# Rebalancing the prologue and the second layer norm: the last K/Q splits move to Pool, weight splits move earlier, stack loads are merged, and the norm is cut into three steps

A Trainium2 kernel in raw Bass, reviewed for correctness before it was run.

## The reference

~~~python
import numpy as np
import jax
import jax.numpy as jnp
def _softmax(x, axis=-1):
    return jax.nn.softmax(x, axis=axis)
def _gelu(x):
    return jax.nn.gelu(x, approximate=True)
def _silu(x):
    return jax.nn.silu(x)
def _sigmoid(x):
    return jax.nn.sigmoid(x)
def _layernorm(x, axis=-1, eps=1e-05):
    m = jnp.mean(x, axis=axis, keepdims=True)
    v = jnp.var(x, axis=axis, keepdims=True)
    return (x - m) / jnp.sqrt(v + eps)
def _scatter_add(tgt, idx, src, axis=0):
    return tgt.at[idx].add(src)
def _segment_sum(src, seg, n):
    return jax.ops.segment_sum(src, seg, n)
kernel_name = 'mk_xattn_ffn_d1_seqx_r4_ca4cc9'
def setup_inputs(seed: int=0):
    np.random.seed(seed)
    _w = jnp.asarray
    def _rec_inputs():
        import jax
        import jax.numpy as jnp
        _rk = jax.random.key(seed)
        x = -0.0002928 + 1 * jax.random.normal(jax.random.fold_in(_rk, 1), (2, 512, 256), jnp.float32)
        _lenS = 512 - jax.random.randint(jax.random.fold_in(_rk, 7), (2,), 0, max(1, 512 // 4) + 1, jnp.int32)
        _lenS2 = 1024 - jax.random.randint(jax.random.fold_in(_rk, 8), (2,), 0, max(1, 1024 // 4) + 1, jnp.int32)
        _ctx_1024P = jax.random.normal(jax.random.fold_in(_rk, 11), (2, 16, 256), jnp.float32)
        _ctx_1024c = jax.random.dirichlet(jax.random.fold_in(_rk, 511), 0.3 * jnp.ones((16,), jnp.float32), (2, 1024))
        _ctx_1024t = jnp.einsum('bsk,bkd->bsd', _ctx_1024c, _ctx_1024P)
        _ctx_1024t = _ctx_1024t * jax.lax.rsqrt(jnp.mean(jnp.square(_ctx_1024t)) + 1e-12) * 0.953939
        ctx_1024 = -1.39393e-06 + 0.999914 * (_ctx_1024t + 0.3 * jax.random.normal(jax.random.fold_in(_rk, 611), (2, 1024, 256), jnp.float32))
        return (x, ctx_1024)
    x, ctx_1024 = _rec_inputs()
    def _L0_xattn_setup():
        import jax, jax.numpy as jnp
        import numpy as np
        D_EMB = 256
        N_HEAD = 16
        D_K = D_EMB // N_HEAD
        def _heads(x):
            B, S, _ = x.shape
            return x.reshape(B, S, N_HEAD, D_K).transpose(0, 2, 1, 3)
        key = jax.random.key(seed)
        ks = jax.random.split(key, 11)
        B, S = (2, 512)
        s = 1.0 / np.sqrt(D_EMB)
        inp = {'Q': jax.random.normal(ks[0], (B, S, D_EMB), jnp.float32), 'K': jax.random.normal(ks[1], (B, S, D_EMB), jnp.float32), 'V': jax.random.normal(ks[2], (B, S, D_EMB), jnp.float32), 'W_Q': jax.random.normal(ks[3], (D_EMB, D_EMB), jnp.float32) * s, 'b_Q': jax.random.normal(ks[4], (D_EMB,), jnp.float32) * s, 'W_K': jax.random.normal(ks[5], (D_EMB, D_EMB), jnp.float32) * s, 'b_K': jax.random.normal(ks[6], (D_EMB,), jnp.float32) * s, 'W_V': jax.random.normal(ks[7], (D_EMB, D_EMB), jnp.float32) * s, 'b_V': jax.random.normal(ks[8], (D_EMB,), jnp.float32) * s, 'W_O': jax.random.normal(ks[9], (D_EMB, D_EMB), jnp.float32) * s, 'b_O': jax.random.normal(ks[10], (D_EMB,), jnp.float32) * s}
        return inp
    _L0_xattn_all = _L0_xattn_setup()
    _L0_xattn_in = {k: v for k, v in _L0_xattn_all.items() if k in ('W_Q', 'b_Q', 'W_K', 'b_K', 'W_V', 'b_V', 'W_O', 'b_O')}
    del _L0_xattn_all
    def _L0_ffn_setup():
        import jax, jax.numpy as jnp
        import numpy as np
        D_MODEL = 256
        H_SHARED = 512
        H_ROUTED = 256
        N_EXPERTS = 8
        TOP_K = 2
        key = jax.random.key(seed)
        ks = jax.random.split(key, 8)
        B, T = (2, 512)
        sc_d = 1.0 / np.sqrt(D_MODEL)
        sc_hs = 1.0 / np.sqrt(H_SHARED)
        sc_hr = 1.0 / np.sqrt(H_ROUTED)
        return {'x': jax.random.normal(ks[0], (B, T, D_MODEL), dtype=jnp.float32), 'router_w': jax.random.normal(ks[1], (N_EXPERTS, D_MODEL), dtype=jnp.float32) * sc_d, 'router_bias': jnp.zeros((N_EXPERTS,), dtype=jnp.float32), 'sw1': jax.random.normal(ks[2], (D_MODEL, H_SHARED), dtype=jnp.float32) * sc_d, 'sw3': jax.random.normal(ks[3], (D_MODEL, H_SHARED), dtype=jnp.float32) * sc_d, 'sw2': jax.random.normal(ks[4], (H_SHARED, D_MODEL), dtype=jnp.float32) * sc_hs, 'ew1': jax.random.normal(ks[5], (N_EXPERTS, D_MODEL, H_ROUTED), dtype=jnp.float32) * sc_d, 'ew2': jax.random.normal(ks[6], (N_EXPERTS, H_ROUTED, D_MODEL), dtype=jnp.float32) * sc_hr}
    _L0_ffn_all = _L0_ffn_setup()
    _L0_ffn_in = {k: v for k, v in _L0_ffn_all.items() if k in ('router_w', 'router_bias', 'sw1', 'sw3', 'sw2', 'ew1', 'ew2')}
    del _L0_ffn_all
    return {'x': x, 'ctx_1024': ctx_1024, 'L0_xattn_W_Q': _L0_xattn_in['W_Q'], 'L0_xattn_b_Q': _L0_xattn_in['b_Q'], 'L0_xattn_W_K': _L0_xattn_in['W_K'], 'L0_xattn_b_K': _L0_xattn_in['b_K'], 'L0_xattn_W_V': _L0_xattn_in['W_V'], 'L0_xattn_b_V': _L0_xattn_in['b_V'], 'L0_xattn_W_O': _L0_xattn_in['W_O'], 'L0_xattn_b_O': _L0_xattn_in['b_O'], 'L0_ffn_router_w': _L0_ffn_in['router_w'], 'L0_ffn_router_bias': _L0_ffn_in['router_bias'], 'L0_ffn_sw1': _L0_ffn_in['sw1'], 'L0_ffn_sw3': _L0_ffn_in['sw3'], 'L0_ffn_sw2': _L0_ffn_in['sw2'], 'L0_ffn_ew1': _L0_ffn_in['ew1'], 'L0_ffn_ew2': _L0_ffn_in['ew2']}
def reference(x, ctx_1024, L0_xattn_W_Q, L0_xattn_b_Q, L0_xattn_W_K, L0_xattn_b_K, L0_xattn_W_V, L0_xattn_b_V, L0_xattn_W_O, L0_xattn_b_O, L0_ffn_router_w, L0_ffn_router_bias, L0_ffn_sw1, L0_ffn_sw3, L0_ffn_sw2, L0_ffn_ew1, L0_ffn_ew2):
    import jax
    import jax.numpy as jnp
    def _L0_xattn_ref(Q, K, V, W_Q, b_Q, W_K, b_K, W_V, b_V, W_O, b_O):
        import jax, jax.numpy as jnp
        import numpy as np
        D_EMB = 256
        N_HEAD = 16
        D_K = D_EMB // N_HEAD
        def _heads(x):
            B, S, _ = x.shape
            return x.reshape(B, S, N_HEAD, D_K).transpose(0, 2, 1, 3)
        q = _heads(Q @ W_Q.T + b_Q)
        k = _heads(K @ W_K.T + b_K)
        v = _heads(V @ W_V.T + b_V)
        scale = 1.0 / jnp.sqrt(jnp.asarray(D_K, q.dtype))
        scores = jnp.einsum('bhqd,bhkd->bhqk', q, k) * scale
        probs = jax.nn.softmax(scores, axis=-1)
        attn = jnp.einsum('bhqk,bhkd->bhqd', probs, v)
        B, H, S, d = attn.shape
        attn = attn.transpose(0, 2, 1, 3).reshape(B, S, H * d)
        return attn @ W_O.T + b_O
    def _L0_ffn_ref(x, router_w, router_bias, sw1, sw3, sw2, ew1, ew2):
        import jax, jax.numpy as jnp
        import numpy as np
        D_MODEL = 256
        H_SHARED = 512
        H_ROUTED = 256
        N_EXPERTS = 8
        TOP_K = 2
        B, T, C = x.shape
        xf = x.reshape(-1, C)
        shared_out = jax.nn.silu(xf @ sw1) * (xf @ sw3) @ sw2
        s = jax.nn.sigmoid((xf @ router_w.T).astype(jnp.float32))
        sel_scores = s + router_bias.astype(jnp.float32)
        _, topk_idx = jax.lax.top_k(sel_scores, TOP_K)
        s_sel = jnp.take_along_axis(s, topk_idx, axis=1)
        denom = s_sel.sum(axis=1, keepdims=True)
        gates = jnp.where(denom > 1e-09, s_sel / (denom + 1e-09), 1.0 / TOP_K).astype(x.dtype)
        one_hot = jax.nn.one_hot(topk_idx, N_EXPERTS, dtype=x.dtype)
        comb = jnp.einsum('nke,nk->ne', one_hot, gates)
        h = jax.nn.gelu(jnp.einsum('nd,edh->neh', xf, ew1), approximate=False)
        y = jnp.einsum('neh,ehd->ned', h, ew2)
        routed_out = jnp.einsum('ned,ne->nd', y, comb)
        return (shared_out + routed_out).reshape(B, T, C)
    x = x + _L0_xattn_ref(_layernorm(x, axis=-1), ctx_1024, ctx_1024, L0_xattn_W_Q, L0_xattn_b_Q, L0_xattn_W_K, L0_xattn_b_K, L0_xattn_W_V, L0_xattn_b_V, L0_xattn_W_O, L0_xattn_b_O)
    x = x + _L0_ffn_ref(_layernorm(x, axis=-1), L0_ffn_router_w, L0_ffn_router_bias, L0_ffn_sw1, L0_ffn_sw3, L0_ffn_sw2, L0_ffn_ew1, L0_ffn_ew2)
    return x
_drawn_inputs = setup_inputs
def setup_inputs(seed=0):
    import zlib
    import numpy as np
    out = dict(_drawn_inputs(seed))
    spreads = {'L0_ffn_router_bias': (0.0, 0.1)}
    factors = {}
    for name, (base, spread) in spreads.items():
        noise = np.random.default_rng([zlib.crc32(name.encode()), seed]).standard_normal(out[name].shape)
        drawn = base * np.exp(spread * noise) if base else spread * noise
        out[name] = jnp.asarray(drawn.astype(out[name].dtype))
    for name, factor in factors.items():
        out[name] = (out[name] * factor).astype(out[name].dtype)
    return out
~~~

## The kernel before

This version passed the check below.

Parts that the change does not touch are left out, as marked.

~~~python
from contextlib import ExitStack
import concourse.bass as bass
from concourse import mybir
F32 = mybir.dt.float32
F32R = mybir.dt.float32r
BF16 = mybir.dt.bfloat16
ALU = mybir.AluOpType
ACT = mybir.ActivationFunctionType
AX = mybir.AxisListType
P = 128
B, S, T, D = 2, 512, 1024, 256
NH, DK = 16, 16
NE, HS = 8, 512
N = 512
KT = D // P
GH = 4
NG = B * NH // GH
HG = NH // GH
QT = S // P
KP = T // P // 2
UG = GH * KP
NU = NG * UG
LEAD = 22
TERMS = 6
KROWS = TERMS * DK
EPS = 1e-5
BF16_ONES = 1.0 + 2.0 ** -9 - 2.0 ** -16
SLOTS = 3
PR = 8
HR = 7
EW = 6
def xattn_ffn(nc, x, ctxT, wqT, wkT, wvT, woP, smalls, bias_rows, sw1, sw3, sw2, ew1, ew2, out):
    splits = [("w", 0), ("c", 0, 0), ("c", 0, 1), ("w", 1), ("w", 2), ("c", 1, 0), ("c", 1, 1)]
    jobs = [("T", 0, 0, 0), ("T", 0, 1, 0), ("K", 0, 0, 0), ("K", 0, 0, 1), ("Q", 0, 0, 0),
            ("K", 0, 1, 0), ("K", 0, 1, 1), ("Q", 0, 1, 0)] + [("V", 0, i, 0) for i in range(4)]
    jobs += [("T", 1, 0, 0), ("T", 1, 1, 0)]
    for m in range(2):
        jobs += [("K", 1, m, 0), ("K", 1, m, 1), ("Q", 1, m, 0)]
    jobs += [("V", 1, i, 0) for i in range(4)] + [("B", 0, 0, 0)]
    NJ = len(jobs)
    kq_jobs = [j for j in jobs if j[0] in "KQ"]
    kq_of = {j: c for c, j in enumerate(kq_jobs)}
    def job_frees(i, upto):
        return sum(1 for n in range(upto) if n % 4 == i)
    def around_unit(n):
        todo = []
        m = n + LEAD
        if m < NU:
            todo += [("max", m)]
        g1 = (m - UG - 2) // UG
        if (m - UG - 2) % UG == 0 and 0 < g1 < NG:
            todo += [("negmax", g1)]
        if n % 2 == 1 and n >= 5:
            q = n // 4 - 1
            if q < NU // 4:
                todo += [("pv", q, (n % 4) // 2)]
        g, r = n // UG - 1, n % UG
        if 0 <= g < NG:
            if r == 3:
                todo += [("evac", g)]
            if r == 5:
                todo += [("recip", g)]
            if g < NG - 1:
                if r == 9:
                    todo += [("sums", g)]
                if r == 11:
                    todo += [("norm", g)]
                if r == 14 and g % HG == HG - 1:
                    todo += [("oproj", g // HG)]
        if n == 6 * UG + 2:
            todo += [("ln2", 0)]
        if n == 6 * UG + 8:
            todo += [("xpose2", 0)]
        if n == 6 * UG + 13:
            todo += [("router", 0)]
        return todo
    steps = [("stats", 0), ("split", 0), ("rstd", 0), ("split", 1), ("norm1", 0), ("split", 2), ("split", 3)]
    steps += [("job", 0), ("job", 1), ("job", 2), ("mid", 0), ("mid", 1), ("job", 3), ("mid", 2), ("job", 4)]
    steps += [("stats", 1), ("mid", 3), ("rstd", 1), ("job", 5), ("mid", 4), ("norm1", 1), ("job", 6), ("split", 4)]
    steps += [("mid", 5), ("ones", 0), ("job", 7), ("split", 5), ("mid", 6), ("split", 6), ("mid", 7), ("ones", 1)]
    m = 0
    for n in range(8, NJ):
        steps.append(("job", n))
        if m < UG and n >= 11:
            steps.append(("max", m))
            m += 1
        if n > 8:
            steps.append(("mid", n - 1))
    steps += [("mid", NJ - 1), ("clear",), ("wo",), ("ones", 2)] + [("max", i) for i in range(m, UG)]
    steps += [("negmax", 0)] + [("max", m) for m in range(UG, LEAD)]
    for n in range(NU + 6):
        if n < NU:
            steps.append(("unit", n))
        steps += around_unit(n)
    pairs = [(tb, k) for tb in range(2) for k in range(4 + NE)]
    steps += [("h", 0), ("h", 1), ("sums", NG - 1), ("norm", NG - 1), ("h", 2), ("h", 3), ("oproj", 1)]
    for p in range(4, len(pairs)):
        tb, k = pairs[p]
        if p == 6:
            steps.append(("ln2", 1))
        steps.append(("h", p))
        if p == 8:
            steps += [("xpose2", 1)]
        if p == 9:
            steps += [("router", 1)]
        if k == 4:
            steps.append(("y", tb * (NE + 1)))
        elif k > 4:
            steps.append(("y", tb * (NE + 1) + k - 4))
        elif k == 0:
            steps.append(("y", tb * (NE + 1) - 1))
    steps.append(("y", 2 * (NE + 1) - 1))
    ring_at = {}
    for st in steps:
        if st[0] in ("max", "negmax", "sums", "oproj", "xpose2", "router", "y"):
            ring_at[st] = len(ring_at)
    def y_of_entry(i):
        tb, k = i // (4 + 2 * NE), i % (4 + 2 * NE)
# ... lines 119 to 122 left out
    NSW = 6
    NCH = NSW + 2 * 2 * NE
    sw_src = [sw1[0:P, :], sw1[P:D, :], sw3[0:P, :], sw3[P:D, :],
              sw2[0:2 * P, :].rearrange("(k p) n -> p k n", p=P), sw2[2 * P:, :].rearrange("(k p) n -> p k n", p=P)]
    EARLY = NSW + EW
# ... lines 128 to 132 left out
    with ExitStack() as ctx:
        def sb(name, shape, dt):
            return ctx.enter_context(nc.sbuf_tensor(name, shape, dt))
        def sem(name):
            return ctx.enter_context(nc.semaphore(name))
        psum = ctx.enter_context(nc.psum_tensor("psum", [P, 8, N], F32))
# ... lines 139 to 142 left out
        SWH = sb("SWH", [P, NSW, 1024], F32R)
        WH = sb("WH", [P, 10, N], F32R)
        XT = sb("XT", [P, 8, N], F32R)
        PB = sb("PB", [P, PR, 2 * N], F32)
        VA = sb("VA", [P, B, 8, NH, DK + 1], F32)
        QS = [sb(f"QS{i}", [P, GH, S], BF16) for i in range(SLOTS)]
        KS = [sb(f"KS{i}", [P, GH, T], BF16) for i in range(SLOTS)]
        RAW = sb("RAW", [P, 2, N], F32)
        TMP = sb("TMP", [P, 4, N], F32)
        PARTS = sb("PARTS", [P, 2, 3, N], BF16)
# ... lines 153 to 185 left out
        WK, WQ, WV = 0, 1, 2
# ... lines 187 to 189 left out
        U, RC, RU = TMP[:, 0, :], TMP[:, 1, :], TMP[:, 3, :]
# ... lines 191 to 196 left out
        qs_d = nc.dram_tensor("qs_d", (B, 2, 3, 2, DK, GH, S), BF16, kind="Internal").ap()
        ks_d = nc.dram_tensor("ks_d", (B, 2, 3, 2, DK, GH, T), BF16, kind="Internal").ap()
# ... lines 199 to 205 left out
        const_step = sem("const_step")
        ones = sem("ones")
        acc_zero = sem("acc_zero")
        var_ready = sem("var_ready")
        std_ready = sem("std_ready")
        dve_chain = sem("dve_chain")
        xn_ready = sem("xn_ready")
        split_hi = sem("split_hi")
        w_lo = sem("w_lo")
        ctx_lo = sem("ctx_lo")
        pool_split = sem("pool_split")
        pool_chain = sem("pool_chain")
        jobs_done = sem("jobs_done")
        job_free = [sem(f"job_free{i}") for i in range(4)]
        xt_hi = sem("xt_hi")
        kq_hi = sem("kq_hi")
        kq_mid = sem("kq_mid")
        kq_split = sem("kq_split")
        kq_stored = [sem(f"kq_stored{c}") for c in range(len(kq_jobs))]
        stk_loaded = [sem(f"stk_loaded{i}") for i in range(SLOTS)]
        bias_loaded = [sem(f"bias_loaded{i}") for i in range(2)]
        ring_full = sem("ring_full")
        ring_empty = sem("ring_empty")
        negm_ready = sem("negm_ready")
        scores_done = sem("scores_done")
        exp_done = sem("exp_done")
        pv_done = sem("pv_done")
        u_ready = sem("u_ready")
        a_hi = sem("a_hi")
        a_lo = sem("a_lo")
        bo_added = sem("bo_added")
        wraw_loaded = [sem(f"wraw_loaded{i}") for i in range(2)]
# ... lines 238 to 251 left out
        def ring_bank(st, i=0):
            return bank[4 + 2 * (ring_at[st] % 2) + i]
        def kq_count(b, m):
            return 3 * (2 * b + m)
        @block.sync
        def _(sp):
            cT = ctxT.rearrange("(k p) t -> p k t", p=P)
            xt = x.rearrange("(t p) d -> p t d", p=P)
            sp.dma_start(x_sb[:, 0:4, :], xt[:, 0:4, :]).then_inc(ld_x[0], 16)
            sp.dma_start(wraw[:, WK], wkT.rearrange("(k p) n -> p k n", p=P)).then_inc(ld_w[WK], 16)
            for tb in range(2):
                sp.dma_start(craw[:, :, tb * N:(tb + 1) * N], cT[:, :, tb * N:(tb + 1) * N]).then_inc(ld_ctx[tb], 16)
            sp.dma_start(wraw[:, WQ], wqT.rearrange("(k p) n -> p k n", p=P)).then_inc(ld_w[WQ], 16)
            sp.dma_start(small[:, :], smalls).then_inc(ld_small, 16)
            sp.dma_start(x_sb[:, 4:8, :], xt[:, 4:8, :]).then_inc(ld_x[1], 16)
            sp.dma_start(wraw[:, WV], wvT.rearrange("(k p) n -> p k n", p=P)).then_inc(ld_w[WV], 16)
            sp.dma_start(craw[:, :, T:], cT[:, :, T:]).then_inc(ld_ctx[2], 16)
            sp.dma_start(woraw, woP).then_inc(ld_wo, 16)
            sp.dma_start(rows[:, :], bias_rows.rearrange("(a n) -> a n", a=1).broadcast_to([P, D + NE]))\
              .then_inc(ld_rows, 16)
            def load_stack(g, which="KQ"):
                b, hg, s = g // HG, g % HG, g % SLOTS
                if hg % 2 == 0:
                    for kind, first, last in (("K", 0, 2), ("Q", 2, 3)):
                        for c in range(kq_count(b, hg // 2) + first, kq_count(b, hg // 2) + last):
                            if kind in which:
                                sp.wait_ge(kq_stored[c], 16)
                if g == 2:
                    sp.wait_ge(jobs_done, jobs.index(("T", 1, 1, 0)) + 1)
                if g >= SLOTS:
                    sp.wait_ge(scores_done, 2 * UG * (g - SLOTS + 1))
                row = 0
                for n in (3, 2, 1):
                    rows = slice(row, row + n * DK)
                    if "K" in which:
                        sp.dma_start(KS[s][rows, :, :].rearrange("r j t -> r (j t)"),
                                     ks_d[b, hg // 2, 0:n, hg % 2].rearrange("p d j t -> p d (j t)"))\
                            .then_inc(stk_loaded[s], 16)
                    if "Q" in which:
                        sp.dma_start(QS[s][rows, :, :].rearrange("r j t -> r (j t)"),
                                     qs_d[b, hg // 2, 3 - n:4 - n, hg % 2].rearrange("o d j t -> o d (j t)")
                                     .broadcast_to([n, DK, GH * S])).then_inc(stk_loaded[s], 16)
                    row += n * DK
            def load_bias(g):
                sp.wait_ge(ring_empty, ring_at[("negmax", g)] + 1)
                for c in range(2):
                    sp.dma_start(QS[g % SLOTS][KROWS + c:KROWS + c + 1, :, :],
                                 nrow[GH * c:GH * c + GH, g % 2, :]).then_inc(bias_loaded[g % 2], 16)
            def load_chunk(c):
                if c == 0:
                    sp.wait_ge(kq_stored[11], 16)
                if c >= 2:
                    sp.wait_ge(w_split, c - 1)
                dst = RAW[:, c % 2, :]
                if c >= 4:
                    dst = dst.rearrange("p (k n) -> p k n", k=2)
                sp.dma_start(dst, chunk_src(c)).then_inc(wraw_loaded[c % 2], 16)
            for c, (kind, b, m, tb) in enumerate(kq_jobs):
                sp.wait_ge(kq_split, c + 1)
                dst = qs_d[b, m] if kind == "Q" else ks_d[b, m, :, :, :, :, tb * N:(tb + 1) * N]
                sp.dma_start(dst.rearrange("p l d j t -> (l d j) p t"), parts[c % 3])\
                    .then_inc(kq_stored[c], 16)
                if c == 1:
                    load_stack(0, "K")
                if c == 2:
                    load_stack(0, "Q")
                if c == 4:
                    load_stack(1)
                if c == 8:
                    load_stack(2)
            load_bias(0)
            for g in range(NG):
                if g + 1 < NG:
                    load_bias(g + 1)
                if g + SLOTS < NG:
                    load_stack(g + SLOTS)
                sp.wait_ge(u_ready, g + 1)
                sp.dma_start(sums16[:, :], U[DK::32, :]).then_inc(su_loaded, 16)
                sp.wait_ge(su_recip, g + 1)
                sp.dma_start(RU[DK::32, :], rsum16[:, :]).then_inc(ru_loaded, 16)
                for c in range(2 * g, min(2 * g + 2, EARLY)):
                    load_chunk(c)
            for c in range(EARLY, NCH):
                load_chunk(c)
            for tb in range(2):
                sp.wait_ge(ring_empty, ring_at[("y", (tb + 1) * (NE + 1) - 1)] + 1)
                sp.dma_start(out.rearrange("(t p) d -> p t d", p=P)[:, 4 * tb:4 * tb + 4, :],
                             x_sb[:, 4 * tb:4 * tb + 4, :]).then_inc(stored, 16)
            sp.wait_ge(stored, 32)
        @block.gpsimd
        def _(pool):
# ... lines 343 to 349 left out
            sv = sel[:, :].rearrange("p (a i) -> p a i", a=4)
            pool.affine_select(out=sv, in_=sv, compare_op=ALU.not_equal, fill=1.0, base=-DK,
                               pattern=[[-32, 4], [0, 32]], channel_multiplier=1).then_inc(consts, 1)
            pool.memset(RU, 0.0).then_inc(ru_zero, 1)
            pool.memset(VA[:, :, :, :, DK:DK + 1], 1.0).then_inc(consts, 1)
            for e in range(NE):
                pool.memset(desc[:, e:e + 1], float(NE - e)).then_inc(consts, 1)
            thirds = 0
            for st in steps:
                if st[0] == "split" and splits[st[1]][0] == "c":
                    _, b, tb = splits[st[1]]
                    c0 = b * T + tb * N
                    pool.wait_ge(split_hi, st[1] + 1)
                    pool.tensor_tensor(ctx_hl[1][:, :, c0:c0 + N], craw[:, :, c0:c0 + N],
                                       raw(ctx_hl[0][:, :, c0:c0 + N]), ALU.subtract).then_inc(ctx_lo, 1)
                    lows = 2 * b + tb + 1
                elif st[0] == "mid" and jobs[st[1]][0] in "KQ":
                    c = kq_of[jobs[st[1]]]
                    pool.wait_ge(kq_mid, c + 1)
                    pool.tensor_tensor(parts[c % 3][:, 2, :], TMP[:, c % 3, :], parts[c % 3][:, 1, :], ALU.subtract)\
                        .then_inc(kq_split, 1)
                    thirds += 1
                elif st[0] == "ones":
                    pool.wait_ge(consts, 3 + 1 + NE)
                    pool.wait_ge(kq_split, thirds)
                    pool.wait_ge(ctx_lo, lows)
                    if st[1] == 2:
                        pool.wait_ge(pool_split, 2)
                        pool.wait_ge(jobs_done, jobs.index(("T", 1, 1, 0)) + 1)
                    pool.memset(KS[st[1]][KROWS:KROWS + 2, :, :].bitcast(F32), BF16_ONES).then_inc(ones, 1)
                    pool.wait_ge(ones, st[1] + 1)
                elif st[0] == "wo":
                    pool.wait_ge(ld_small, 16)
                    pool.tensor_scalar(rw[:, 0], rw_raw, 1.0, 1.0, ALU.mult, ALU.mult).then_inc(pool_chain, 1)
                    pool.wait_ge(ld_wo, 16)
                    pool.tensor_scalar(wo_hl[0], woraw, 1.0, 1.0, ALU.mult, ALU.mult).then_inc(pool_chain, 1)
                    pool.wait_ge(pool_chain, 2)
                    pool.tensor_tensor(rw[:, 1], rw_raw, raw(rw[:, 0]), ALU.subtract).then_inc(pool_split, 1)
                    pool.tensor_tensor(wo_hl[1], woraw, raw(wo_hl[0]), ALU.subtract).then_inc(pool_split, 1)
            pool.wait_ge(xn_ready, 8)
            pool.wait_ge(job_free[(NJ - 1) % 4], job_frees((NJ - 1) % 4, NJ))
            for t in range(8):
                pool.tensor_tensor(x_sb[:, t, :], x_sb[:, t, :], bo_sb[:, :], ALU.add).then_inc(bo_added, 1)
            def split_chunk(c):
# ... lines 394 to 396 left out
                else:
                    s = (c - NSW) % EW
                    hi, lo = R1[:, s, 0:N], R1[:, s, N:]
                    if c == NSW:
                        pool.wait_ge(jobs_done, NJ)
                    if c >= EARLY:
                        q = (c - EARLY) // 2
                        pool.wait_ge(ring_full, ring_at[("y", q // NE * (NE + 1) + 1 + q % NE)] + 1)
                pool.tensor_scalar(hi, RAW[:, c % 2, :], 1.0, 1.0, ALU.mult, ALU.mult).then_inc(pool_chain, 1)
                pool.wait_ge(pool_chain, 3 + c)
                pool.tensor_tensor(lo, RAW[:, c % 2, :], raw(hi), ALU.subtract).then_inc(w_split, 1)
            for g in range(NG):
                for c in range(2 * g, min(2 * g + 2, EARLY)):
                    split_chunk(c)
                pool.wait_ge(a_hi, g + 1)
                pool.tensor_tensor(ao[g % HG][1], RC, raw(ao[g % HG][0]), ALU.subtract).then_inc(a_lo, 1)
            for c in range(EARLY, NCH):
                split_chunk(c)
        @block.scalar
        def _(act):
# ... lines 417 to 419 left out
            def split_high(i):
# ... lines 421 to 424 left out
                else:
                    act.wait_ge(ld_ctx[it[2] if it[1] == 0 else 2], 16)
                    c0 = it[1] * T + it[2] * N
                    act.activation(ctx_hl[0][:, :, c0:c0 + N], craw[:, :, c0:c0 + N], ACT.Copy).then_inc(split_hi, 1)
            def job(n):
                kind, b, m, tb = jobs[n]
                if kind == "T":
                    act.wait_ge(jobs_done, n + 1)
                    act.activation(xt_hl[0][:, m, b, :], bank[n % 4][:, :], ACT.Copy).then_inc(xt_hi, 1)
                if kind == "V":
                    act.wait_ge(jobs_done, n + 1)
                    act.activation(VA[:, b, 2 * m:2 * m + 2, :, 0:DK],
                                   bank[n % 4].rearrange("p (t h d) -> p t h d", t=2, h=NH), ACT.Copy)\
                       .then_inc(job_free[n % 4], 1)
                if kind in "KQ":
                    c = kq_of[jobs[n]]
# ... lines 441 to 443 left out
                    if c >= 3:
                        act.wait_ge(kq_split, c - 2)
                        act.wait_ge(kq_stored[c - 3], 16)
                    bias = bqk[:, m:m + 1] if kind == "Q" else bqk[:, 2 + m:3 + m]
                    act.activation(TMP[:, c % 3, :], bank[n % 4][:, :], ACT.Identity, bias=bias).then_inc(kq_hi, 1)
                    act.activation(parts[c % 3][:, 0, :], bank[n % 4][:, :], ACT.Identity, bias=bias)\
                        .then_inc(job_free[n % 4], 1)
            def unit(n):
                if n >= PR:
# ... lines 453 to 457 left out
                for i in range(2):
                    act.wait_ge(scores_done, 2 * n + i + 1)
                    act.activation(PB[:, n % PR, i * N:(i + 1) * N], bank[(2 * n + i) % 3], ACT.Exp,
                                   scale=DK ** -0.5).then_inc(exp_done, 1)
            def hidden(p):
                tb, k = pairs[p]
                act.wait_ge(h_full, p + 1)
                if p == 0:
                    act.wait_ge(pv_done, 2 * (NU // 4 - 1))
                for i in range(1 if k < 4 else 2):
                    e = entry_of_pair(p) + i
                    if e >= 4:
                        act.wait_ge(ht_ready, e - 3)
                    act.activation(PB[:, e % 4, N:], bank[2 * (p % 2) + i], ACT.Silu if k < 4 else ACT.Gelu)\
                       .then_inc(g_ready, 1)
            for st in steps:
                if st[0] == "split":
                    split_high(st[1])
                elif st[0] == "job":
                    job(st[1])
                elif st[0] in ("rstd", "ln2"):
                    deviation(st[1] + (1 if st[0] == "rstd" else 3), slice(4 * st[1], 4 * st[1] + 4))
                elif st[0] == "unit":
                    unit(st[1])
                elif st[0] == "evac":
                    g = st[1]
                    act.wait_ge(pv_done, 2 * (g + 1) * KP)
                    if g:
                        act.wait_ge(ring_empty, ring_at[("sums", g - 1)] + 1)
                    else:
                        act.wait_ge(kq_split, len(kq_jobs))
                        act.wait_ge(acc_zero, 1)
                    act.activation(U, acc, ACT.Copy).then_inc(u_ready, 1)
                elif st[0] == "norm":
                    g = st[1]
                    act.wait_ge(ring_empty, ring_at[("sums", g)] + 1)
                    if g == 0:
                        act.wait_ge(jobs_done, NJ)
                    if g == HG:
                        act.wait_ge(ring_full, ring_at[("oproj", 0)] + 1)
                    act.activation(ao[g % HG][0], RC, ACT.Copy).then_inc(a_hi, 1)
                elif st[0] == "xpose2":
                    b = st[1]
                    act.wait_ge(ring_full, ring_at[st] + 1)
                    for i in range(2):
                        act.activation(xt_hl[0][:, i, b, :], ring_bank(st, i), ACT.Copy).then_inc(t2_hi, 1)
# ... lines 504 to 511 left out
        def _(dve):
            chain = [0]
            def link(ins):
                chain[0] += 1
                ins.then_inc(dve_chain, 1)
                dve.wait_ge(dve_chain, chain[0])
            def layer_stats(tiles):
                for t in tiles:
                    last = dve.bn_stats(stats[:, t, :], x_sb[:, t, :])
# ... lines 521 to 533 left out
            def normalise(t):
                dve.tensor_scalar(xn[:, t, :], x_sb[:, t, :], mv[:, t, 0:1], rstd[:, t:t + 1],
                                  ALU.subtract, ALU.mult).then_inc(xn_ready, 1)
            def split_low(i):
                it = splits[i]
                if it[0] == "w":
                    dve.wait_ge(split_hi, i + 1)
                    dve.tensor_tensor(w_hl[it[1]][1], wraw[:, it[1]], raw(w_hl[it[1]][0]), ALU.subtract)\
                        .then_inc(w_lo, 1)
            def job(n):
                kind, b, m, tb = jobs[n]
                if kind == "T":
                    i = 2 * b + m
                    dve.wait_ge(xt_hi, i + 1)
                    dve.tensor_tensor(xt_hl[1][:, m, b, :], bank[n % 4][:, :], raw(xt_hl[0][:, m, b, :]), ALU.subtract)\
                        .then_inc(job_free[n % 4], 1)
                if kind in "KQ":
                    c = kq_of[jobs[n]]
                    dve.wait_ge(kq_hi, c + 1)
                    dve.wait_ge(job_free[n % 4], n // 4 + 1)
                    link(dve.tensor_tensor(TMP[:, c % 3, :], TMP[:, c % 3, :], parts[c % 3][:, 0, :], ALU.subtract))
                    dve.tensor_copy(parts[c % 3][:, 1, :], TMP[:, c % 3, :]).then_inc(kq_mid, 1)
                if kind == "B":
                    dve.wait_ge(jobs_done, n + 1)
                    dve.wait_ge(ld_rows, 16)
                    dve.tensor_tensor(bo_sb[:, :], bank[n % 4][:, 0:D], bo_sb[:, :], ALU.add)\
                       .then_inc(job_free[n % 4], 1)
            def route(st):
                b = st[1]
                ts = slice(4 * b, 4 * b + 4)
                (lg, e_, s_, sel_, eq, w_, oh, oh2, both, prod) = (rt[:, i, ts] for i in range(10))
                dst = comb[:, ts, :]
# ... lines 566 to 572 left out
                dve.wait_ge(rt_logits, b + 1)
                dve.tensor_copy(rs[:, 0, 0:1], lg[:, 0, 0:1]).then_inc(ring_empty, 1)
                dve.wait_ge(rt_exp, b + 1)
                bc = lambda v: v.broadcast_to([P, 4, NE])
# ... lines 577 to 602 left out
            def hidden(p):
                tb, k = pairs[p]
                for i in range(1 if k < 4 else 2):
# ... lines 606 to 609 left out
                    if k < 4:
                        dve.tensor_tensor(gt, gt, bank[2 * (p % 2) + 1], ALU.mult).then_inc(h_free[p % 2], 1)
                        dve.wait_ge(h_free[p % 2], shared_before(pairs, p))
                    if e >= HR:
                        dve.wait_ge(ring_full, ring_at[("y", y_of_entry(e - HR))] + 1)
                    elif e == 2:
                        dve.wait_ge(ring_full, ring_at[("oproj", 1)] + 1)
                    link(dve.tensor_copy(hi, gt))
                    dve.tensor_tensor(lo, gt, raw(hi), ALU.subtract).then_inc(ht_ready, 1)
            def add_y(y):
                tb, k = y // (NE + 1), y % (NE + 1)
                ring_wait(("y", y))
                for t in range(4):
# ... lines 623 to 626 left out
                    else:
                        last = dve.scalar_tensor_tensor(out=dst, in0=src, scalar=comb[:, 4 * tb + t, k - 1:k],
                                                        in1=dst, op0=ALU.mult, op1=ALU.add)
                last.then_inc(ring_empty, 1)
                dve.wait_ge(ring_empty, ring_at[("y", y)] + 1)
            def ring_wait(st):
                dve.wait_ge(ring_full, ring_at[st] + 1)
            def maxima(m):
                g, r = m // UG, m % UG
                ring_wait(("max", m))
                k0 = 4 + 2 * (ring_at[("max", m)] % 2)
                dve.tensor_reduce(negm[:, g % 2, r // QT, r % QT:r % QT + 1],
                                  psum[:, k0:k0 + 2, :].rearrange("p a n -> p (a n)"), AX.X, ALU.max, negate=True)\
                   .then_inc(ring_empty, 1)
                if r == UG - 1:
                    dve.wait_ge(ring_empty, ring_at[("max", m)] + 1)
                    nv = negm[:, g % 2].rearrange("p j q -> p q j")
                    link(dve.tensor_copy(nhl[:, g % 2, :, 0, :], nv))
# ... lines 645 to 649 left out
            for st in steps:
                if st[0] == "mid":
                    job(st[1])
                elif st[0] == "clear":
                    dve.wait_ge(job_free[3], job_frees(3, NJ))
                    dve.memset(acc, 0.0).then_inc(acc_zero, 1)
                elif st[0] == "split":
                    split_low(st[1])
                elif st[0] == "stats":
                    dve.wait_ge(ld_x[st[1]], 16)
                    layer_stats(range(4 * st[1], 4 * st[1] + 4))
                elif st[0] == "norm1":
                    refine_rstd(1 + st[1], slice(4 * st[1], 4 * st[1] + 4))
                    for t in range(4 * st[1], 4 * st[1] + 4):
                        normalise(t)
                elif st[0] == "ln2":
                    b = st[1]
                    if b == 0:
                        dve.wait_ge(scores_done, 2 * 6 * UG)
                    dve.wait_ge(ring_empty, ring_at[("oproj", b)] + 1)
                    layer_stats(range(4 * b, 4 * b + 4))
                    refine_rstd(3 + b, slice(4 * b, 4 * b + 4))
                    for t in range(4 * b, 4 * b + 4):
                        normalise(t)
                elif st[0] == "xpose2":
                    b = st[1]
                    ring_wait(st)
                    xt_low(0, b, ring_bank(st, 0))
                    xt_low(1, b, ring_bank(st, 1)).then_inc(ring_empty, 1)
                elif st[0] == "router":
                    route(st)
                elif st[0] == "max":
                    maxima(st[1])
                elif st[0] == "negmax":
                    g = st[1]
                    ring_wait(st)
# ... lines 686 to 688 left out
                    if g >= 2:
                        dve.wait_ge(bias_loaded[g % 2], 32 * (g // 2))
                    dve.tensor_copy(nrow[:, g % 2, :], src[0:2 * GH, :]).then_inc(ring_empty, 1)
                elif st[0] == "sums":
                    g = st[1]
                    ring_wait(st)
                    src = ring_bank(st)
                    if g:
                        dve.wait_ge(a_lo, g)
                    dve.tensor_tensor(RC, src[:, :], U, ALU.mult).then_inc(ring_empty, 1)
                elif st[0] == "recip":
                    dve.wait_ge(su_loaded, 16 * (st[1] + 1))
# ... lines 701 to 703 left out
                elif st[0] == "oproj":
# ... lines 705 to 707 left out
                    for i in range(2):
                        t = 4 * b + 2 * i
                        dst = x_sb[:, t:t + 2, :]
                        last = dve.tensor_tensor(dst, ring_bank(st, i).rearrange("p (t n) -> p t n", t=2), dst, ALU.add)
                    last.then_inc(ring_empty, 1)
                elif st[0] == "h":
                    hidden(st[1])
# ... lines 715 to 717 left out
        def _(pe):
            def product(dst, a_hl, b_hl, first=True, last=True):
                for i, (u, v) in enumerate(((0, 0), (0, 1), (1, 0))):
                    r = pe.matmul(dst, a_hl[u], b_hl[v], start=first and i == 0, stop=last and i == 2)
                return r
            def job(n):
                kind, b, m, tb = jobs[n]
                o = bank[n % 4]
                if n >= 4:
                    pe.wait_ge(job_free[n % 4], n // 4)
                if kind == "B":
                    pe.wait_ge(ld_small, 16)
# ... lines 730 to 745 left out
                elif kind == "Q":
                    pe.wait_ge(w_lo, 2)
                    for kt in range(KT):
                        t = jobs.index(("T", b, kt, 0))
                        pe.wait_ge(job_free[t % 4], t // 4 + 1)
                    for kt in range(KT):
                        r = product(o[:, :], [w[:, kt, m * P:(m + 1) * P] for w in w_hl[WQ]],
# ... lines 753 to 762 left out
            def ring_wait(st):
                if ring_at[st] >= 2:
                    pe.wait_ge(ring_empty, ring_at[st] - 1)
            for st in steps:
                if st[0] == "job":
                    job(st[1])
                elif st[0] == "unit":
# ... lines 770 to 773 left out
                    if r == 0:
                        pe.wait_ge(bias_loaded[g % 2], 32 * (g // 2 + 1))
                        if g < SLOTS:
                            pe.wait_ge(ones, g + 1)
                        pe.wait_ge(stk_loaded[s], 96 * (g // SLOTS + 1))
                    for i in range(2):
                        t = 2 * n + i
                        if t < 3:
                            pe.wait_ge(job_free[t], job_frees(t, NJ))
                        else:
                            pe.wait_ge(exp_done, t - 2)
# ... lines 785 to 787 left out
                elif st[0] == "max":
# ... lines 789 to 791 left out
                    if r == 0:
                        pe.wait_ge(stk_loaded[s], 96 * (g // SLOTS + 1))
                    ring_wait(st)
                    for half in range(2):
                        last = pe.matmul(ring_bank(st, half), QS[s][0:KROWS, j, qt * P:(qt + 1) * P],
                                         KS[s][0:KROWS, j, half * N:(half + 1) * N], start=True, stop=True)
                    last.then_inc(ring_full, 1)
                elif st[0] == "negmax":
                    g = st[1]
# ... lines 801 to 803 left out
                    for qt in range(QT):
                        last = pe.matmul(o[0:2 * GH, qt * P:(qt + 1) * P],
                                         nhl[:, g % 2, qt].rearrange("p c j -> p (c j)"), identb[:, :],
                                         start=True, stop=True)
                    last.then_inc(ring_full, 1)
                elif st[0] == "pv":
                    q, kk = st[1:]
# ... lines 811 to 819 left out
                    for j in range(GH):
                        last = pe.matmul(acc[32 * j:32 * j + DK + 1, :], VA[:, b, 2 * kp + kk, GH * hg + j, :],
                                         PB[:, (4 * q + j) % PR, kk * N:(kk + 1) * N],
                                         start=(kp == 0 and kk == 0), stop=(kp == KP - 1 and kk == 1))
                    last.then_inc(pv_done, 1)
                elif st[0] == "sums":
                    g = st[1]
# ... lines 827 to 830 left out
                elif st[0] == "oproj":
# ... lines 832 to 835 left out
                    for i in range(2):
                        o = ring_bank(st, i)
                        for t in range(2):
                            t0 = (2 * i + t) * P
                            for hg in range(HG):
                                last = product(o[:, t * D:(t + 1) * D], [a[:, t0:t0 + P] for a in ao[hg]],
                                               [w[:, hg, :] for w in wo_hl], hg == 0, hg == HG - 1)
                    last.then_inc(ring_full, 1)
                elif st[0] == "xpose2":
                    b = st[1]
# ... lines 846 to 852 left out
                elif st[0] == "router":
                    b = st[1]
                    pe.wait_ge(ring_empty, ring_at[("xpose2", b)] + 1)
                    ring_wait(st)
                    o = ring_bank(st)
# ... lines 858 to 862 left out
                elif st[0] == "h":
# ... lines 864 to 870 left out
                    if tb and k == 0:
                        pe.wait_ge(ring_empty, ring_at[("xpose2", 1)] + 1)
                    if p >= 2:
                        if pairs[p - 2][1] < 4:
# ... lines 875 to 910 left out
_OUTS = [((1024, 256), 'float32')]
def kernel(**inputs):
# ... lines 913 to 939 left out
    for name, v in data.items():
        v = _np.ascontiguousarray(v)
        arrays[f"in_{name}_dram"] = v
        args.append(nc.dram_tensor(f"in_{name}_dram", v.shape, _mybir.dt.from_np(v.dtype), kind="ExternalInput").ap())
    args.append(nc.dram_tensor("out_0_dram", (B * S, D), F32, kind="ExternalOutput").ap())
# ... lines 945 to 948 left out
~~~

## The change

The change spreads work more evenly over the engines while the pipeline fills and around the second layer norm. The remainder and middle bf16 part of the last three K/Q projections (`c >= POOL_MID`) move from the Vector engine to Pool, which already computes the third part, with a new semaphore `kq_rest` ordering Pool's own steps. The W_V split and the output-projection/router split run earlier, and the slot-0 K and Q stacks load in one call after their third store. The old `ln2` step becomes `stats2`, `rstd2` and `norm2`, placed a few units apart so that neither the Vector engine nor the Scalar engine stalls on the other between statistics and normalisation.

~~~diff
--- before.py
+++ after.py
@@ -37,8 +37,9 @@
     for m in range(2):
         jobs += [("K", 1, m, 0), ("K", 1, m, 1), ("Q", 1, m, 0)]
     jobs += [("V", 1, i, 0) for i in range(4)] + [("B", 0, 0, 0)]
     NJ = len(jobs)
+    POOL_MID = 9
     kq_jobs = [j for j in jobs if j[0] in "KQ"]
     kq_of = {j: c for c, j in enumerate(kq_jobs)}
     def job_frees(i, upto):
         return sum(1 for n in range(upto) if n % 4 == i)
@@ -66,28 +67,34 @@
                 if r == 11:
                     todo += [("norm", g)]
                 if r == 14 and g % HG == HG - 1:
                     todo += [("oproj", g // HG)]
-        if n == 6 * UG + 2:
-            todo += [("ln2", 0)]
-        if n == 6 * UG + 8:
+        if n == 6 * UG + 1:
+            todo += [("stats2", 0)]
+        if n == 6 * UG + 4:
+            todo += [("rstd2", 0)]
+        if n == 6 * UG + 6:
+            todo += [("norm2", 0)]
+        if n == 6 * UG + 9:
             todo += [("xpose2", 0)]
         if n == 6 * UG + 13:
             todo += [("router", 0)]
         return todo
     steps = [("stats", 0), ("split", 0), ("rstd", 0), ("split", 1), ("norm1", 0), ("split", 2), ("split", 3)]
-    steps += [("job", 0), ("job", 1), ("job", 2), ("mid", 0), ("mid", 1), ("job", 3), ("mid", 2), ("job", 4)]
-    steps += [("stats", 1), ("mid", 3), ("rstd", 1), ("job", 5), ("mid", 4), ("norm1", 1), ("job", 6), ("split", 4)]
+    steps += [("job", 0), ("job", 1), ("job", 2), ("mid", 0), ("mid", 1), ("split", 4), ("job", 3), ("mid", 2), ("job", 4)]
+    steps += [("stats", 1), ("mid", 3), ("rstd", 1), ("job", 5), ("mid", 4), ("norm1", 1), ("job", 6)]
     steps += [("mid", 5), ("ones", 0), ("job", 7), ("split", 5), ("mid", 6), ("split", 6), ("mid", 7), ("ones", 1)]
     m = 0
     for n in range(8, NJ):
         steps.append(("job", n))
+        if n == 13:
+            steps.append(("wo",))
         if m < UG and n >= 11:
             steps.append(("max", m))
             m += 1
         if n > 8:
             steps.append(("mid", n - 1))
-    steps += [("mid", NJ - 1), ("clear",), ("wo",), ("ones", 2)] + [("max", i) for i in range(m, UG)]
+    steps += [("mid", NJ - 1), ("clear",), ("ones", 2)] + [("max", i) for i in range(m, UG)]
     steps += [("negmax", 0)] + [("max", m) for m in range(UG, LEAD)]
     for n in range(NU + 6):
         if n < NU:
             steps.append(("unit", n))
@@ -96,9 +103,9 @@
     steps += [("h", 0), ("h", 1), ("sums", NG - 1), ("norm", NG - 1), ("h", 2), ("h", 3), ("oproj", 1)]
     for p in range(4, len(pairs)):
         tb, k = pairs[p]
         if p == 6:
-            steps.append(("ln2", 1))
+            steps += [("stats2", 1), ("rstd2", 1), ("norm2", 1)]
         steps.append(("h", p))
         if p == 8:
             steps += [("xpose2", 1)]
         if p == 9:
@@ -218,8 +225,9 @@
         jobs_done = sem("jobs_done")
         job_free = [sem(f"job_free{i}") for i in range(4)]
         xt_hi = sem("xt_hi")
         kq_hi = sem("kq_hi")
+        kq_rest = sem("kq_rest")
         kq_mid = sem("kq_mid")
         kq_split = sem("kq_split")
         kq_stored = [sem(f"kq_stored{c}") for c in range(len(kq_jobs))]
         stk_loaded = [sem(f"stk_loaded{i}") for i in range(SLOTS)]
@@ -268,30 +276,26 @@
             sp.dma_start(craw[:, :, T:], cT[:, :, T:]).then_inc(ld_ctx[2], 16)
             sp.dma_start(woraw, woP).then_inc(ld_wo, 16)
             sp.dma_start(rows[:, :], bias_rows.rearrange("(a n) -> a n", a=1).broadcast_to([P, D + NE]))\
               .then_inc(ld_rows, 16)
-            def load_stack(g, which="KQ"):
+            def load_stack(g):
                 b, hg, s = g // HG, g % HG, g % SLOTS
                 if hg % 2 == 0:
-                    for kind, first, last in (("K", 0, 2), ("Q", 2, 3)):
-                        for c in range(kq_count(b, hg // 2) + first, kq_count(b, hg // 2) + last):
-                            if kind in which:
-                                sp.wait_ge(kq_stored[c], 16)
+                    for c in range(kq_count(b, hg // 2), kq_count(b, hg // 2) + 3):
+                        sp.wait_ge(kq_stored[c], 16)
                 if g == 2:
                     sp.wait_ge(jobs_done, jobs.index(("T", 1, 1, 0)) + 1)
                 if g >= SLOTS:
                     sp.wait_ge(scores_done, 2 * UG * (g - SLOTS + 1))
                 row = 0
                 for n in (3, 2, 1):
                     rows = slice(row, row + n * DK)
-                    if "K" in which:
-                        sp.dma_start(KS[s][rows, :, :].rearrange("r j t -> r (j t)"),
-                                     ks_d[b, hg // 2, 0:n, hg % 2].rearrange("p d j t -> p d (j t)"))\
-                            .then_inc(stk_loaded[s], 16)
-                    if "Q" in which:
-                        sp.dma_start(QS[s][rows, :, :].rearrange("r j t -> r (j t)"),
-                                     qs_d[b, hg // 2, 3 - n:4 - n, hg % 2].rearrange("o d j t -> o d (j t)")
-                                     .broadcast_to([n, DK, GH * S])).then_inc(stk_loaded[s], 16)
+                    sp.dma_start(QS[s][rows, :, :].rearrange("r j t -> r (j t)"),
+                                 qs_d[b, hg // 2, 3 - n:4 - n, hg % 2].rearrange("o d j t -> o d (j t)")
+                                 .broadcast_to([n, DK, GH * S])).then_inc(stk_loaded[s], 16)
+                    sp.dma_start(KS[s][rows, :, :].rearrange("r j t -> r (j t)"),
+                                 ks_d[b, hg // 2, 0:n, hg % 2].rearrange("p d j t -> p d (j t)"))\
+                        .then_inc(stk_loaded[s], 16)
                     row += n * DK
             def load_bias(g):
                 sp.wait_ge(ring_empty, ring_at[("negmax", g)] + 1)
                 for c in range(2):
@@ -310,12 +314,10 @@
                 sp.wait_ge(kq_split, c + 1)
                 dst = qs_d[b, m] if kind == "Q" else ks_d[b, m, :, :, :, :, tb * N:(tb + 1) * N]
                 sp.dma_start(dst.rearrange("p l d j t -> (l d j) p t"), parts[c % 3])\
                     .then_inc(kq_stored[c], 16)
-                if c == 1:
-                    load_stack(0, "K")
                 if c == 2:
-                    load_stack(0, "Q")
+                    load_stack(0)
                 if c == 4:
                     load_stack(1)
                 if c == 8:
                     load_stack(2)
@@ -363,9 +365,18 @@
                     pool.tensor_tensor(ctx_hl[1][:, :, c0:c0 + N], craw[:, :, c0:c0 + N],
                                        raw(ctx_hl[0][:, :, c0:c0 + N]), ALU.subtract).then_inc(ctx_lo, 1)
                     lows = 2 * b + tb + 1
                 elif st[0] == "mid" and jobs[st[1]][0] in "KQ":
-                    c = kq_of[jobs[st[1]]]
+                    n = st[1]
+                    c = kq_of[jobs[n]]
+                    if c >= POOL_MID:
+                        pool.wait_ge(kq_hi, c + 1)
+                        pool.wait_ge(job_free[n % 4], n // 4 + 1)
+                        pool.tensor_tensor(TMP[:, c % 3, :], TMP[:, c % 3, :], parts[c % 3][:, 0, :], ALU.subtract)\
+                            .then_inc(kq_rest, 1)
+                        pool.wait_ge(kq_rest, c - POOL_MID + 1)
+                        pool.tensor_scalar(parts[c % 3][:, 1, :], TMP[:, c % 3, :], 1.0, 1.0, ALU.mult, ALU.mult)\
+                            .then_inc(kq_mid, 1)
                     pool.wait_ge(kq_mid, c + 1)
                     pool.tensor_tensor(parts[c % 3][:, 2, :], TMP[:, c % 3, :], parts[c % 3][:, 1, :], ALU.subtract)\
                         .then_inc(kq_split, 1)
                     thirds += 1
@@ -474,9 +485,9 @@
                 if st[0] == "split":
                     split_high(st[1])
                 elif st[0] == "job":
                     job(st[1])
-                elif st[0] in ("rstd", "ln2"):
+                elif st[0] in ("rstd", "rstd2"):
                     deviation(st[1] + (1 if st[0] == "rstd" else 3), slice(4 * st[1], 4 * st[1] + 4))
                 elif st[0] == "unit":
                     unit(st[1])
                 elif st[0] == "evac":
@@ -546,9 +557,9 @@
                     i = 2 * b + m
                     dve.wait_ge(xt_hi, i + 1)
                     dve.tensor_tensor(xt_hl[1][:, m, b, :], bank[n % 4][:, :], raw(xt_hl[0][:, m, b, :]), ALU.subtract)\
                         .then_inc(job_free[n % 4], 1)
-                if kind in "KQ":
+                if kind in "KQ" and kq_of[jobs[n]] < POOL_MID:
                     c = kq_of[jobs[n]]
                     dve.wait_ge(kq_hi, c + 1)
                     dve.wait_ge(job_free[n % 4], n // 4 + 1)
                     link(dve.tensor_tensor(TMP[:, c % 3, :], TMP[:, c % 3, :], parts[c % 3][:, 0, :], ALU.subtract))
@@ -661,14 +672,16 @@
                 elif st[0] == "norm1":
                     refine_rstd(1 + st[1], slice(4 * st[1], 4 * st[1] + 4))
                     for t in range(4 * st[1], 4 * st[1] + 4):
                         normalise(t)
-                elif st[0] == "ln2":
+                elif st[0] == "stats2":
+                    b = st[1]
+                    dve.wait_ge(ring_empty, ring_at[("oproj", b)] + 1)
+                    layer_stats(range(4 * b, 4 * b + 4))
+                elif st[0] == "norm2":
                     b = st[1]
                     if b == 0:
                         dve.wait_ge(scores_done, 2 * 6 * UG)
-                    dve.wait_ge(ring_empty, ring_at[("oproj", b)] + 1)
-                    layer_stats(range(4 * b, 4 * b + 4))
                     refine_rstd(3 + b, slice(4 * b, 4 * b + 4))
                     for t in range(4 * b, 4 * b + 4):
                         normalise(t)
                 elif st[0] == "xpose2":
~~~

## The check

The check is the build for the chip, then a run in the instruction-level simulator with its race detector on. The run must end, and the outputs must be finite and agree with the reference within bounds. The ways it can end:

A. it passes
B. a data race: two accesses to the same memory (SBUF, PSUM or DRAM) that nothing orders, a PSUM bank conflict among them
C. a semaphore race: a wait that different increments can meet, or an increment or clear that is not ordered with a wait and can change what the wait sees
D. deadlock or hang: instructions wait on each other for ever, whether the build finds the cycle, the simulator stops, or the run times out
E. NaN or inf turns up in an output or on the way
F. wrong values: finite, but they differ from the reference by more than the check allows
G. a read of memory that was never written or still holds another tile's data, or an access out of bounds
H. the build refuses the kernel: no space, an operand or instruction that the hardware rules do not allow, or a check of the builder such as low-precision accumulation
I. the chip stops the program with an error

## The review, before the run

**Pool's middle split, c = 9, 10, 11 (jobs 17, 18, 19).** This has the most new synchronisation.
- ACT writes `TMP[:, c % 3, :]` (inc `kq_hi`), then `parts[c % 3][:, 0, :]` (inc `job_free[n % 4]`).
- Pool waits `kq_hi >= c + 1` and `job_free[n % 4] >= n // 4 + 1`, which is 5 for all three jobs. These are the waits DVE used.
- The in-place subtract is fenced by `kq_rest >= 1, 2, 3`. The copy into part 1 is fenced by `kq_mid >= c + 1` before the third part reads it. Per the Trainium skill's "GPSIMD Engine Reference", consecutive Pool instructions are no barrier between the Q7 cores, so these waits matter, and both are present.
- Both operands are SBUF, so Pool touches no PSUM. Pool already runs a mixed F32/BF16 `tensor_tensor` and the `tensor_scalar` multiply by 1.0. The arithmetic is unchanged.

**`kq_mid` now has two incrementing engines.** DVE gives 9 increments (c = 0..8). Pool passes `kq_mid >= 9` at c = 8 before its own first increment, so values 10 to 12 can only come from Pool. No wait is ambiguous.

**Reuse of TMP and parts.**
- ACT still waits `kq_split >= c - 2` and `kq_stored[c - 3]` before overwriting, and Pool inherits that order through `kq_hi`.
- U is `TMP[:, 0, :]`, and `evac` for g = 0 waits `kq_split >= 12`.
- RC is `TMP[:, 1, :]`, used at c = 10, and DVE no longer writes it there. DVE's first RC write follows `evac`, `u_ready`, SP, `su_loaded` and `recip`, so Pool's last access is ordered before it.
- SP's store waits `kq_split >= c + 1`, which covers all three parts.

**`wo` after job 13.**
- It still lies between `ones` 1 and `ones` 2, so the `pool_split >= 2` wait is met by an earlier Pool step.
- `pool_chain` is 2 after it, so `pool_chain >= 3 + c` in `split_chunk` still matches.
- The early write of `wo_hl` is the main layout question. WH has 10 blocks of N: three weights, high and low, take 6, and `wo_hl` at 4 x 256 floats, twice, takes 4. The sizes fit exactly without overlap, though the view definitions are not shown.
- `woraw` is loaded at the start without waits, so an earlier read is harmless.

**Split 4 earlier.** The order 0..6 is kept on ACT, so `split_hi >= i + 1` stays right. `w_lo` still counts weights in order. The W_V load sits in SP's wait-free prefix, so ACT cannot block it.

**Merged `load_stack(0)`.** It waits `kq_stored[0..2]` after SP has issued all three stores. Six DMAs of 16 give the 96 that PE waits for. The first `max` comes at n = 11, long after job 4.

**Second layer norm.** UG = 16.
- `oproj` 0 is at n = 78, `stats2` at 97, `rstd2` at 100, `norm2` at 102, `xpose2` at 105 and `router` at 109.
- Every producer precedes its consumer in `steps`, and ACT, DVE and PE walk that list in order, so no cycle appears among them.
- The `scores_done >= 192` wait stays with `norm2`, before `normalise` writes `xn`. That array seems to share slot 2, which group 5 uses last.
- `layer_stats` reads only x_sb and keeps its `ring_empty` wait. The statistics buffers are not visibly aliased. In any case, DVE has already consumed `max` 119, which PE issued after unit 97.
- Block 1 runs the three steps back to back, equivalent to the old order.

**Ring.** At n = 105 the order is `max` 127, `sums` 5, `xpose2` 0. `ring_at` is recomputed, banks follow its parity, and DVE still gives one `ring_empty` increment per entry in that order. ACT performs `xpose2` before `norm` 5, and neither waits on a later step.

**`ones` 2.** Its waits still drain every earlier Pool write: `kq_split` reaches 12, the new intermediates were already waited for, and `pool_split` is 2.

The place that deserves the least trust is the early `wo` write, because the views of `wo_hl` and `rw` are hidden.

Chances: A 89%, B 4%, C 1.5%, D 2%, E 0.5%, F 1.5%, G 0.5%, H 1%, I 0%.

Forecast: A

## The result

The version passed the check.

## Which parts matter

Each of these was run through the same check:

- the change without its part at lines 272 to 317 (from `def load_stack(g, which="KQ"):`) of the kernel before: passed the check
- the change without its part at lines 367 to 478 (from `c = kq_of[jobs[st[1]]]`) of the kernel before: deadlocked ("DeadlockException: Deadlock detected! / simulate(): machine quiescent with 52 timeline(s) still parked — deadlock: /   core 0 I-107: parked on SemWait { wait: SyncWait { sync_type: semaphore, id: 133, ant_name: Some("kq_split"), wait_mode: sem_ge_imm, wait_value: Some(10), wait_reg: None }, receive_overhead_ns: 0 }")
- the change without its part at lines 550 to 670 (from `if kind in "KQ":`) of the kernel before: failed with a data race ("RaceCondition: Single-core race (core 0) / READ(TMP) without proper synchronization with prior op WRITE(TMP) which is DVE instruction #70, but this READ is only synchronized with DVE instructions through #68. / Prior Instruction I-1615 : DVE TensorTensor wait:S[job_free1]>=5 out=[dt.float32@TMP_set:[[2048, 128], [1, 512]]] in=[dt.float32@TMP_set:[[2048, 128], [1, 512]], dt.bfloat16@PARTS_set:[[3072, 128], [1, 512]]] op=AluOpType.subtract  update:S[dve_chain]++1")

## Why

The change is right because each piece of moved work keeps the waits it needs and is issued by exactly one engine.

**Ownership of the middle split.** DVE takes the K/Q jobs with `kq_of[jobs[n]] < POOL_MID`, and Pool takes those with `c >= POOL_MID`. The two conditions must be complements. Two runs show what happens when they are not, though each left-out part also held lines of the second layer norm.
- **Without lines 367 to 478**, nobody splits c = 9, 10, 11. DVE leaves `kq_mid` at 9. Pool reaches `pool.wait_ge(kq_mid, c + 1)` for c = 9, which asks for 10, ahead of its tenth `kq_split` increment. SP stands at `sp.wait_ge(kq_split, c + 1)` for c = 9, the wait for 10 that the message names. This is a missing increment, not a cycle.
- **Without lines 550 to 670**, both engines split c = 9. The message names a DVE subtract in place on TMP that waits `job_free1` at 5. Among the K/Q jobs only job 17, c = 9, has that wait. It then names a read of TMP ordered with DVE only through #68, while that write is #70. The reader is not named. Pool's subtract on the same slice fits, since its waits cover ACT's writes and no DVE write of that trip.

**Waits that moved with the work.** Pool waits `kq_hi >= c + 1` for TMP and `job_free[n % 4] >= n // 4 + 1` for part 0. The second value is 5 for jobs 17, 18 and 19. It can only mean the job itself. PE waits for 4 before issuing that job, and for 5 before jobs 21, 22 and 23. A copy that dropped the `job_free` wait would leave the read of part 0 unordered with ACT's second activation (not run).

**Two engines on `kq_mid`.** DVE supplies 1 to 9. Pool passes 9 at c = 8 before its own first increment, so 10 to 12 are Pool's alone. Another value of `POOL_MID` would not blur this, since Pool waits on `kq_mid` for each K/Q job in order, DVE's last one included.

**Reuse of TMP.** U and RC are slices of TMP. ACT's first `evac` waits `kq_split` for all 12 jobs. DVE's first write of RC comes after `recip`, which waits `su_loaded`. SP issues that load only after `u_ready`.

**The early `wo` step.** It still stands before `("ones", 2)`, whose Pool code waits `pool_split` at 2. Placed after it, Pool would wait on its own later instruction (not run). `pool_chain` is 2 after this step, so `pool.wait_ge(pool_chain, 3 + c)` still fits.

**The second layer norm.** `stats2`, `rstd2` and `norm2` stand at n = 97, 100 and 102, in the order producer, deviation, consumer. `oproj` 0 is at n = 78, before its `ring_empty` wait. `scores_done >= 192` stays with the step that writes `xn`; `stats2` no longer waits for it, and the check reported no race there. `xpose2` now follows `max` 127 and `sums` 5 in the ring, and `ring_at` is rebuilt from the same list.

**Stack loads.** The run without lines 272 to 317 passed, so both the split and the merged forms pass the check. Each gives 96 increments.

The runs do not settle which new step positions matter. No run isolates the early `wo`, the earlier `("split", 4)`, or the three norm steps. Where `wo_hl` lies is not shown; the check reported no race on it.

## On a chip

Whether the move to Pool saves time is open. The Trainium skill's "SBUF — State Buffer" says that a Vector instruction with two SBUF inputs contends with a GpSimd instruction that reads SBUF, so the moved steps may block Vector work or be blocked by it. Nothing shown measures that here.

## The review in hindsight

The forecast was right. The step that decided it was the count on the shared semaphore: "values 10 to 12 can only come from Pool". Together with the copied waits `kq_hi >= c + 1` and `job_free` at 5, it closed the riskiest part. The two failing runs show that the kernel is sensitive to this handover: a missing owner hung and a double owner raced.

One reason given went further than its source. The review said of the `kq_rest` and `kq_mid` fences that "consecutive Pool instructions are no barrier between the Q7 cores, so these waits matter". The hazard on the skill's "GPSIMD Engine Reference" page concerns partitions that a different core wrote. These operands map partition to partition, so each core reads what it wrote itself. That page does not show that the chip needs the fences here, but nothing shown says that they can be dropped, and no run left them out.

The review put its least trust in the early `wo` write. That caution was fair, and the pass shows no conflict there.

## What to carry to other kernels

When trips of a loop move from one engine to another, check that the two conditions split the trips exactly: a trip owned by nobody can starve a later wait, and a trip owned by both can race on its buffer. Check too that the new owner has every wait the old one had, and that any order the old engine's own instruction stream gave is now given by a wait. If the two engines share a completion semaphore and a wait asks for less than their total, count which values each can supply and show that the wait can be met by only one set of increments, as here, where a wait stands between the last of one and the first of the other.
